# A change to a kernel

A Trainium2 kernel in Tile. Each change is traced through the code before it is run; then its result is given, and at the end why.

## The inputs

From the reference program:

~~~python
kernel_name = 'mk_cond_resid_d1_seqx_r4_d36b50'
def setup_inputs(seed: int=0):
    np.random.seed(seed)
    _w = jnp.asarray
    def _rec_inputs():
        import jax
        import jax.numpy as jnp
        _rk = jax.random.key(seed)
        x = -0.0005207 + 1.001 * jax.random.normal(jax.random.fold_in(_rk, 1), (8, 512, 256), jnp.float32)
        _lenS = 512 - jax.random.randint(jax.random.fold_in(_rk, 7), (8,), 0, max(1, 512 // 4) + 1, jnp.int32)
        _lenS2 = 512 - jax.random.randint(jax.random.fold_in(_rk, 8), (8,), 0, max(1, 512 // 4) + 1, jnp.int32)
        fside_Bx8_0 = jax.random.uniform(jax.random.fold_in(_rk, 11), (8, 8), jnp.float32, 0.0, 0.556406)
        condB_sharedgateprob = jax.random.uniform(jax.random.fold_in(_rk, 12), (8,), jnp.float32, 0.0, 0.794948)
        return (x, fside_Bx8_0, condB_sharedgateprob)
    x, fside_Bx8_0, condB_sharedgateprob = _rec_inputs()
    def _L0_cond_setup():
        import jax, jax.numpy as jnp
        import numpy as np
        E, B, S, D, F = (8, 2, 256, 256, 1024)
        key = jax.random.key(seed)
        ks = jax.random.split(key, 9)
        sc_d = 1.0 / np.sqrt(D)
        sc_f = 1.0 / np.sqrt(F)
        hidden_states = jax.random.normal(ks[0], (B, S, D), dtype=jnp.float32)
        gating_probs = jax.nn.softmax(jax.random.normal(ks[1], (B, E), dtype=jnp.float32), axis=-1)
        shared_gate_prob = jax.nn.sigmoid(jax.random.normal(ks[2], (B, 1), dtype=jnp.float32))
        Wg = jax.random.normal(ks[3], (E, D, F), dtype=jnp.float32) * sc_d
        Wu = jax.random.normal(ks[4], (E, D, F), dtype=jnp.float32) * sc_d
        Wd = jax.random.normal(ks[5], (E, F, D), dtype=jnp.float32) * sc_f
        Sg = jax.random.normal(ks[6], (D, F), dtype=jnp.float32) * sc_d
        Su = jax.random.normal(ks[7], (D, F), dtype=jnp.float32) * sc_d
        Sd = jax.random.normal(ks[8], (F, D), dtype=jnp.float32) * sc_f
        return {'hidden_states': hidden_states, 'gating_probs': gating_probs, 'shared_gate_prob': shared_gate_prob, 'Wg': Wg, 'Wu': Wu, 'Wd': Wd, 'Sg': Sg, 'Su': Su, 'Sd': Sd}
    _L0_cond_all = _L0_cond_setup()
    _L0_cond_in = {k: v for k, v in _L0_cond_all.items() if k in ('Wg', 'Wu', 'Wd', 'Sg', 'Su', 'Sd')}
    del _L0_cond_all
    return {'x': x, 'fside_Bx8_0': fside_Bx8_0, 'condB_sharedgateprob': condB_sharedgateprob, 'L0_cond_Wg': _L0_cond_in['Wg'], 'L0_cond_Wu': _L0_cond_in['Wu'], 'L0_cond_Wd': _L0_cond_in['Wd'], 'L0_cond_Sg': _L0_cond_in['Sg'], 'L0_cond_Su': _L0_cond_in['Su'], 'L0_cond_Sd': _L0_cond_in['Sd']}
~~~

## The kernel

This version passes the check below.

~~~python
from contextlib import ExitStack
import concourse.bass as bass
import concourse.tile as tile
from concourse import mybir
from concourse.bass import ts
from concourse.masks import make_identity
from concourse._compat import with_exitstack
F32 = mybir.dt.float32
AF = mybir.ActivationFunctionType
ALU = mybir.AluOpType
PSUM = bass.MemoryType.PSUM
@with_exitstack
def kernel_body(
    ctx: ExitStack,
    tc: tile.TileContext,
    x: bass.AP,
    gates: bass.AP,
    shared_gate: bass.AP,
    Wg: bass.AP,
    Wu: bass.AP,
    Wd: bass.AP,
    Sg: bass.AP,
    Su: bass.AP,
    Sd: bass.AP,
    out: bass.AP,
):
    nc = tc.nc
    B, S, D = x.shape
    E, _, F = Wg.shape
    P = 128
    HS = S // 2
    NT = S // P
    NE = E + 1
    NR = 4
    NH = B // NR
    C8 = (0.0, 0.5, -0.5, 1.0, -1.0, 2.0, -2.0, 4.0)
    CD = (0.0, 1.0, -1.0, 2.0)
    const = ctx.enter_context(tc.tile_pool(name="const", bufs=1))
    wpool = ctx.enter_context(tc.tile_pool(name="w", bufs=5))
    upool = ctx.enter_context(tc.tile_pool(name="u", bufs=4))
    fpool = ctx.enter_context(tc.tile_pool(name="wf", bufs=4))
    xpool = ctx.enter_context(tc.tile_pool(name="x4", bufs=4))
    vpool = ctx.enter_context(tc.tile_pool(name="v", bufs=3))
    pdpool = ctx.enter_context(tc.tile_pool(name="pd", bufs=4))
    hpool = ctx.enter_context(tc.tile_pool(name="h", bufs=5))
    sumpool = ctx.enter_context(tc.tile_pool(name="sum", bufs=9))
    tpool = ctx.enter_context(tc.tile_pool(name="t", bufs=1))
    apool = ctx.enter_context(tc.tile_pool(name="ap", bufs=1))
    vspool = ctx.enter_context(tc.tile_pool(name="vs", bufs=5))
    spool = ctx.enter_context(tc.tile_pool(name="s", bufs=3))
    dpool = ctx.enter_context(tc.tile_pool(name="d", bufs=5))
    udpool = ctx.enter_context(tc.tile_pool(name="ud", bufs=2))
    iopool = ctx.enter_context(tc.tile_pool(name="io", bufs=2))
    dram = ctx.enter_context(
        tc.tile_pool(name="dram", bufs=1, space=bass.MemoryType.DRAM)
    )
    ps_g = ctx.enter_context(tc.tile_pool(name="ps_g", bufs=3, space=PSUM))
    ps_o = ctx.enter_context(tc.tile_pool(name="ps_o", bufs=1, space=PSUM))
    ps_s = ctx.enter_context(tc.tile_pool(name="ps_s", bufs=1, space=PSUM))
    ident = const.tile([P, P], F32, name="ident")
    make_identity(nc, ident)
    gp = nc.gpsimd
    ve = nc.vector
    paced = [False]
    def behind_in_order(ins, name):
        tc.add_manual_dep(
            ins.ins, name,
            mybir.DependencyInfo(
                mybir.DependencyClass.NoSync, mybir.DependencyReason.DATA
            ),
        )
    def transfer(to, at):
        ins = nc.sync.dma_start(to, at)
        if paced[0]:
            traced = reversed(nc.cur_bb.bb.instructions)
            product = next(i for i in traced if i.engine == mybir.EngineType.PE)
            behind_in_order(ins, product.name)
    def mm(to, w, b, start):
        nc.tensor.matmul(to, w, b, start=start, stop=True, skip_group_check=True)
    def weights(e):
        return (Wg[e], Wu[e], Wd[e]) if e < E else (Sg, Su, Sd)
    coef = const.tile([P, NE, B], F32, name="coef")
    gt = const.tile([P, B, E], F32, name="gt")
    sgt = const.tile([P, B], F32, name="sgt")
    def load_gates():
        transfer(
            gt.rearrange("p b e -> p (b e)"),
            gates.rearrange("b e -> (b e)").partition_broadcast(P),
        )
        transfer(sgt, shared_gate.partition_broadcast(P))
    def make_coef():
        rest = const.tile([P, B], F32, name="rest")
        gp.tensor_scalar(rest, sgt, -1.0, 1.0, ALU.mult, ALU.add)
        for e in range(E):
            gp.tensor_tensor(coef[:, e, :], gt[:, :, e], rest, ALU.mult)
        gp.tensor_copy(coef[:, E, :], sgt)
    def new_po(name):
        return ps_o.tile([P, S], F32, tag="po", name=name)
    def new_stage(name):
        return ps_s.tile([P, S], F32, tag="st", name=name)
    def staged(name, at, c, shape=None):
        st = new_stage(name)
        to = st if shape is None else shape(st)
        if c == 1.0:
            nc.scalar.copy(to, at)
        else:
            nc.scalar.mul(to, at, c)
        return to
    def new_g(m, name):
        return ps_g.tile([P, S], F32, tag=f"g{m}", name=name)
    zero = const.tile([P, P], mybir.dt.bfloat16, name="zero")
    def touch(bank):
        nc.tensor.matmul(
            bank.rearrange("p (t d) -> p t d", t=NT), zero,
            zero.unsqueeze(1).to_broadcast([P, NT, P]), start=True, stop=True,
        )
    def touch_banks():
        banks = [
            pool.tile([P, S], F32, tag=tag, name=f"touch{tag}{k}")
            for pool, tag, n in (
                (ps_g, "g0", 3), (ps_g, "g1", 3), (ps_o, "po", 1)
            )
            for k in range(n)
        ]
        ve.memset(zero, 0.0)
        warm = const.tile([P, 1], F32, name="warm")
        nc.scalar.activation(warm, ident[:, 0:1], AF.Silu)
        for bank in banks:
            touch(bank)
    hub_dram, form_dram = {}, {}
    hub, raw_x = {}, {}
    def dram_tile(name, shape):
        return dram.tile(shape, F32, tag=name, name=name)
    def first_rows(rows):
        for b in range(NR):
            if b % 2 == 0:
                odd = iopool.tile([P, 2, S], F32, tag="io", name=f"xo{b}_0")
            A = apool.tile([P, S], F32, tag=f"accb{b}", name=f"xa{b}_0")
            B = odd[:, b % 2]
            raw_x[b] = A, B
            xv = hub[b] = apool.tile([P, S], F32, tag=f"accB{b}", name=f"xv{b}_0")
            for k in (1, 0):
                pt = (new_po if b % 2 and not k else lambda name: new_g(0, name))(f"ptx{b}_{k}")
                at = pt.rearrange("d (l t h) -> d t h l", l=4, h=32)
                for t in range(NT):
                    nc.tensor.transpose(at[:, t], rows[b][:, t, ts(k, P)], ident)
                nc.scalar.copy(raw_x[b][k], pt)
                if k == 1:
                    continue
                for s in range(2):
                    c = C8[2 * b + s]
                    if c == 0.0:
                        ve.tensor_copy(xv[:, ts(s, HS)], pt[:, ts(s, HS)])
                    else:
                        ve.scalar_tensor_tensor(
                            xv[:, ts(s, HS)], B[:, ts(s, HS)], -c,
                            pt[:, ts(s, HS)], ALU.mult, ALU.add,
                        )
            to = hub_dram[0, b] = dram_tile(f"xd0_{b}", [P, 2, S])
            transfer(to[:, 0], xv)
            transfer(to[:, 1], B)
            yield
    def first_forms():
        for b, b2, k in FORMS_0:
            i, js = (2 * b, (2 * b + 1,)) if b2 == b else (2 * b + k, (2 * b2, 2 * b2 + 1))
            n, name = len(js), f"f{b}{b2}{k}"
            v = vpool.tile([P, n, HS], F32, tag="v", name=f"v{name}")
            vb = xpool.tile([P, 2, n, HS], F32, tag="x4", name=f"vb{name}")
            def staged_x(r):
                st = new_stage(f"x{r}{name}")[:, : n * HS]
                return st.rearrange("p (j s) -> p j s", j=n)
            vi, vj = half(hub[b], i % 2), hub[b2].rearrange("p (j s) -> p j s", j=2)
            st = staged_x(0)
            nc.scalar.copy(st, vi.unsqueeze(1).to_broadcast([P, n, HS]))
            ve.tensor_tensor(v, st, vj[:, 2 - n :], ALU.subtract)
            for r in range(2):
                st = staged_x(1 + r)
                for q, j in enumerate(js):
                    d = C8[i] - C8[j]
                    nc.scalar.mul(
                        st[:, q], half(raw_x[b if r else b2][1], (i if r else j) % 2),
                        -d if r else d,
                    )
                ve.tensor_tensor(vb[:, r], st, v, ALU.subtract if r else ALU.add)
            at = form_dram[0, (b, b2, k)] = dram_tile(f"xf0_{b}{b2}{k}", [P, 3, n, HS])
            transfer(at[:, 0], v)
            transfer(at[:, 1:3], vb)
            yield
    class Unit:
        pass
    units = []
    for h in range(NH):
        for e in range(NE):
            u = Unit()
            u.n, u.h, u.e = len(units), h, e
            u.opens, u.closes = e == 0, e == NE - 1
            u.name = f"{h}_{e}"
            u.WR, u.WD, u.Pt, u.Dt, u.rows, u.cols, u.HB, u.X = ({} for _ in range(8))
            u.UD, u.V, u.S, u.at = {}, {}, {}, {}
            units.append(u)
    def half(t, s):
        return t[:, ts(s, HS)]
    def load_weights(u, b):
        t = u.WR[b] = wpool.tile([P, 2, 2, 2, P], F32, tag="w", name=f"w{u.name}_{b}")
        for m in range(2):
            transfer(
                t[:, m].rearrange("p k j f -> p k (j f)"),
                weights(u.e)[m][:, ts(b, 2 * P)].rearrange("(k p) f -> p k f", p=P),
            )
    def make_at(u, b):
        t = u.WR[b]
        first = 1 if C8[2 * b] == 0.0 else 0
        st = new_stage(f"at{u.name}_{b}").rearrange("p (m j f) -> p m j f", m=2, j=2)
        for j in range(first, 2):
            nc.scalar.mul(st[:, :, j], t[:, :, 0, j], C8[2 * b + j])
        at = t[:, :, 1]
        if u.n == 0 and b < NR - 1:
            at = fpool.tile([P, 2, 2, P], F32, tag="wf", name=f"at{b}_0")
            if first:
                nc.scalar.copy(at[:, :, 0], t[:, :, 1, 0])
        u.at[b] = at
        ve.tensor_tensor(at[:, :, first:], st[:, :, first:], t[:, :, 1, first:], ALU.add)
    def settle_at(u):
        for b in range(NR - 1):
            to = u.WR[b][:, :, 1]
            nc.scalar.copy(to, u.at[b])
            u.at[b] = to
    def load_d(u, b):
        t = u.WD[b] = dpool.tile([P, 2, D], F32, tag="wd", name=f"wd{u.name}_{b}")
        transfer(
            t,
            weights(u.e)[2][2 * b * P : (2 * b + 2) * P].rearrange("(c p) d -> p c d", p=P),
        )
    def make_ad(u, b):
        t = u.WD[b]
        if CD[b] != 0.0:
            st = staged(
                f"ad{u.name}_{b}", t[:, :, :P], CD[b],
                lambda st: st[:, : 2 * P].rearrange("p (c d) -> p c d", c=2),
            )
            ve.tensor_tensor(t[:, :, P:], st, t[:, :, P:], ALU.add)
    def form_d(u, b, b2):
        made = u.UD[b, b2] = udpool.tile(
            [P, 2, 3, P], F32, tag="ud", name=f"ud{u.name}_{b}{b2}"
        )
        U = made[:, :, 0]
        gp.tensor_tensor(U, u.WD[b][:, :, P:], u.WD[b2][:, :, P:], ALU.subtract)
        d = CD[b] - CD[b2]
        if d != 1.0:
            gp.tensor_scalar(U, U, 1.0 / d, 0.0, ALU.mult, ALU.add)
        for r, row in enumerate((b, b2)):
            gp.tensor_tensor(made[:, :, 1 + r], U, u.WD[row][:, :, :P], ALU.subtract)
    accs = [{} for _ in range(NH)]
    def tile_of(h, key):
        accs[h][key] = apool.tile(
            [P, S], F32, tag=f"acc{key[0]}{key[1]}", name=f"acc{key[0]}{key[1]}_{h}"
        )
        return accs[h][key]
    def put(h, key, bank, s):
        acc = accs[h]
        if key not in acc:
            if s == 1.0:
                nc.scalar.copy(tile_of(h, key), bank)
            else:
                nc.scalar.mul(tile_of(h, key), bank, s)
        elif s == 1.0:
            ve.tensor_add(acc[key], bank, acc[key])
        elif s == -1.0:
            ve.tensor_sub(acc[key], acc[key], bank)
        else:
            ve.scalar_tensor_tensor(acc[key], bank, s, acc[key], ALU.mult, ALU.add)
    takes = []
    def taken(ins):
        if takes:
            behind_in_order(ins, takes[-1])
        takes.append(ins.ins.name)
    class Task:
        def __init__(self, u, kind, b, b2=None, k=None):
            self.u, self.kind, self.b, self.b2, self.k = u, kind, b, b2, k
            self.plain = u.n == 0 and (b2 < NR - 1 if kind == "C" else kind == "S" and b < 3)
            self.name = f"{kind}{b}{'' if b2 is None else b2}{'' if k is None else k}_{u.name}"
            self.kept = kind == "H" and (u.n == 0 or u.n == 1 and b < 2)
            self.bank, self.other = {}, {}
            if kind == "C":
                self.i, self.js = 2 * b + k, (2 * b2, 2 * b2 + 1)
                self.key = b, b2, k
            elif kind == "S":
                self.i, self.js = 2 * b, (2 * b + 1,)
                self.key = b, b, 0
            self.w = P * len(self.js) if kind != "H" else 0
        def load(self):
            u = self.u
            if self.kind == "H":
                if not self.kept:
                    t = xpool.tile([P, 2, S], F32, tag="x4", name=f"xv{self.name}")
                    transfer(t, hub_dram[u.h, self.b])
                    self.xv = t[:, 0], t[:, 1]
                return
            if self.plain:
                return
            n = len(self.js)
            self.v = vpool.tile([P, n, HS], F32, tag="v", name=f"v{self.name}")
            self.vb = xpool.tile([P, 2, n, HS], F32, tag="x4", name=f"vb{self.name}")
            at = form_dram[u.h, self.key]
            transfer(self.v, at[:, 0])
            transfer(self.vb, at[:, 1:3])
        def form_u(self):
            u, n = self.u, len(self.js)
            if self.plain:
                return
            at_i = u.at[self.b][:, :, self.i % 2]
            t = self.U = upool.tile([P, 2, n, P], F32, tag="u", name=f"u{self.name}")
            st = new_stage(f"su{self.name}").rearrange("p (q m f) -> p m q f", m=2, q=2)
            for q, j in enumerate(self.js):
                d = C8[self.i] - C8[j]
                if d == 1.0:
                    nc.scalar.copy(st[:, :, q], at_i)
                else:
                    nc.scalar.mul(st[:, :, q], at_i, 1.0 / d)
            for q, j in enumerate(self.js):
                d = C8[self.i] - C8[j]
                at_j = u.at[j // 2][:, :, j % 2]
                ve.scalar_tensor_tensor(
                    t[:, :, q], at_j, -1.0 / d, st[:, :, q], ALU.mult, ALU.add
                )
        def form_w(self, r):
            u, n = self.u, len(self.js)
            if self.plain:
                return
            if n == 1:
                if r == 0:
                    t = self.Ws = fpool.tile([P, 2, 2, P], F32, tag="wf", name=f"w{self.name}")
                    gp.tensor_tensor(
                        t, self.U.to_broadcast([P, 2, 2, P]),
                        u.WR[self.b][:, :, 0], ALU.subtract,
                    )
                    self.W = t[:, :, 0:1], t[:, :, 1:2]
                return
            if r == 0:
                self.W = []
            t = fpool.tile([P, 2, 2, P], F32, tag="wf", name=f"w{self.name}_{r}")
            a_i = u.WR[self.b][:, :, 0, self.i % 2].unsqueeze(2).to_broadcast([P, 2, 2, P])
            gp.tensor_tensor(
                t, self.U, a_i if r == 0 else u.WR[self.b2][:, :, 0], ALU.subtract
            )
            self.W.append(t)
        def seed(self, m):
            if self.kind == "H":
                return
            u = self.u
            if self.kind == "S":
                if m == 0:
                    return
                bank = self.bank[0] = new_g(1, f"b{self.name}")
                if self.plain:
                    return
                p = u.Pt[self.b]
                bank = bank.rearrange("p (m s) -> p m s", m=2)
                nc.scalar.copy(bank, p[:, :, HS:])
                ve.tensor_sub(bank, bank, p[:, :, :HS])
                return
            bank = self.bank[m] = new_g(m, f"b{self.name}_{m}")
            if self.plain:
                return
            nc.scalar.copy(bank, u.Pt[self.b2][:, m])
            pi = u.Pt[self.b][:, m, ts(self.k, HS)]
            bank = bank.rearrange("p (j s) -> p j s", j=2)
            ve.tensor_sub(bank, bank, pi.unsqueeze(1).to_broadcast([P, 2, HS]))
        def alone(self):
            u, b = self.u, self.b
            self.seed(1)
            self.other[0] = new_g(1, f"o{self.name}")
            for k in (1, 0):
                for bank, s in ((self.bank[0], 0), (self.other[0], 1)):
                    for n in range(2):
                        mm(
                            half(bank, n), u.WR[b][:, n, k, 1 - s],
                            half(raw_x[b][k], s), n == 0 and k == 1,
                        )
            for r in range(2):
                self.stage2(1, r)
        def stage1(self, m):
            u = self.u
            if self.kind == "H":
                if self.kept:
                    self.xv = hub[self.b], raw_x[self.b][1]
                t, xv = u.WR[self.b], self.xv
                bank = self.bank[m] = new_g(m, f"b{self.name}_{m}")
                for j in range(2):
                    mm(half(bank, j), t[:, m, 0, j], half(xv[0], j), j == 0)
                if m == 0:
                    u.Pt[self.b] = pdpool.tile([P, 2, S], F32, tag="P", name=f"P{self.name}")
                    u.Dt[self.b] = pdpool.tile([P, 2, S], F32, tag="D", name=f"D{self.name}")
                nc.scalar.copy(u.Pt[self.b][:, m], bank)
            elif self.kind == "S":
                if m:
                    return
                bank = self.bank[0]
                for n in range(2):
                    if self.plain:
                        mm(
                            half(bank, n), u.WR[self.b][:, n, 0, 1],
                            half(raw_x[self.b][0], 0), n == 0,
                        )
                    else:
                        mm(half(bank, n), self.U[:, n, 0], self.v[:, 0], False)
            else:
                bank = self.bank[m]
                for q in range(2):
                    if self.plain:
                        mm(
                            half(bank, q), u.WR[self.b2][:, m, 0, q],
                            half(raw_x[self.b][0], self.k), q == 0,
                        )
                    else:
                        mm(half(bank, q), self.U[:, m, q], self.v[:, q], False)
        def take(self, m):
            if self.kind == "C":
                other = self.other[m] = new_g(m, f"o{self.name}_{m}")
                if not self.plain:
                    taken(ve.tensor_sub(other, self.u.Dt[self.b2][:, m], self.bank[m]))
            elif self.kind == "S" and m and not self.plain:
                bank, other = self.bank[0], self.other[0]
                taken(ve.tensor_sub(
                    other.rearrange("p (m s) -> p m s", m=2),
                    self.u.Dt[self.b][:, :, HS:],
                    bank.rearrange("p (m s) -> p m s", m=2),
                ))
        def silu(self, bank):
            s = spool.tile([P, S], F32, tag="sg", name=f"sg{self.name}_{nc.next_id() if False else len(sgs)}")
            sgs.append(0)
            nc.scalar.activation(s, bank, AF.Silu)
            return s
        def row(self):
            u, b = self.u, self.b
            if b not in u.rows:
                u.rows[b] = sumpool.tile([P, 2, S], F32, tag="sum", name=f"r{b}_{u.name}")
            return u.rows[b]
        def feature(self, to, s, row, bank):
            b = NR * self.u.h + row
            ve.scalar_tensor_tensor(
                to, s, coef[:, self.u.e, b : b + 1], bank, ALU.mult, ALU.mult
            )
        def stage2(self, m, r):
            u, b, b2 = self.u, self.b, self.b2
            if self.kind == "H":
                if r:
                    return
                t, xv, bank = u.WR[b], self.xv, self.bank[m]
                for j in range(2):
                    mm(half(bank, j), u.at[b][:, m, j], half(xv[1], j), False)
                if m == 0:
                    self.sg = self.silu(bank)
                else:
                    R = self.row()
                    diag = R.rearrange("p e (h s) -> p (e h) s", h=2)[:, 0:4:3]
                    self.feature(
                        diag, self.sg.rearrange("p (h s) -> p h s", h=2), b,
                        bank.rearrange("p (h s) -> p h s", h=2),
                    )
                nc.scalar.copy(u.Dt[b][:, m], bank)
            elif self.kind == "S":
                if m == 0:
                    return
                bank = self.other[0] if r == 0 else self.bank[0]
                for n in range(2):
                    if self is tasks[0]:
                        pass
                    elif self.plain:
                        for k in range(r, 2):
                            mm(
                                half(bank, n), u.WR[b][:, n, k, r],
                                half(raw_x[b][k], 1 - r), n == 0 and k == 0,
                            )
                    else:
                        mm(half(bank, n), self.W[r][:, n, 0], self.vb[:, r, 0], False)
                if r == 1 and not self.plain:
                    as2 = bank.rearrange("p (m s) -> p m s", m=2)
                    ve.tensor_add(as2, as2, u.Dt[b][:, :, :HS])
                s = spool.tile([P, S], F32, tag="sg", name=f"sg{self.name}_{r}")[:, :HS]
                nc.scalar.activation(s, half(bank, 0), AF.Silu)
                R = self.row()
                self.feature(half(R[:, r], 1 - r), s, b, half(bank, 1))
            else:
                bank = self.other[m] if r == 0 else self.bank[m]
                if self.plain and r == 0:
                    for k in range(2):
                        mm(bank, u.WR[b][:, m, k, self.k], raw_x[b2][k], k == 0)
                for q in range(2):
                    if not self.plain:
                        mm(half(bank, q), self.W[r][:, m, q], self.vb[:, r, q], False)
                    elif r == 1:
                        mm(
                            half(bank, q), u.WR[b2][:, m, 1, q],
                            half(raw_x[b][1], self.k), False,
                        )
                if r == 1 and not self.plain:
                    as2 = bank.rearrange("p (j s) -> p j s", j=2)
                    ve.tensor_add(
                        as2, as2,
                        u.Dt[b][:, m, ts(self.k, HS)].unsqueeze(1).to_broadcast([P, 2, HS]),
                    )
                if m == 0:
                    s = spool.tile([P, S], F32, tag="sg", name=f"sg{self.name}_{r}")
                    nc.scalar.activation(s, bank, AF.Silu)
                    self.other["s", r] = s
                    return
                s = self.other["s", r]
                for key in ((b, b2), (b2, b)):
                    if key not in u.HB:
                        u.HB[key] = hpool.tile(
                            [P, 2, S], F32, tag="h", name=f"h{key[0]}{key[1]}_{u.name}"
                        )
                if r == 0:
                    self.feature(u.HB[b, b2][:, self.k], s, b2, bank)
                else:
                    self.feature(
                        u.HB[b2, b][:, :, ts(self.k, HS)],
                        s.rearrange("p (j s) -> p j s", j=2), b,
                        bank.rearrange("p (j s) -> p j s", j=2),
                    )
        def finish(self):
            u, b, b2 = self.u, self.b, self.b2
            if self.kind != "C" or self.k == 0:
                return
            if last(u) and (b, b2) in PLAIN:
                return
            t = u.X[b, b2] = tpool.tile([P, 2, S], F32, tag="t", name=f"X{b}{b2}_{u.name}")
            for q in range(2):
                st = new_stage(f"sx{b}{b2}{q}_{u.name}")
                nc.scalar.copy(st, u.HB[b2, b][:, q])
                ve.tensor_sub(t[:, q], st, u.HB[b, b2][:, q])
            for what in (("c", b2, (b, b2)), ("c", b, (b2, b)), ("r", b, (b, b2)), ("r", b2, (b2, b))):
                sums.append((u, *what))
    sgs = []
    sums = []
    def add_sum():
        u, which, n, at = sums.pop(0)
        if which == "r":
            gp.tensor_tensor(u.rows[n], u.rows[n], u.HB[at], ALU.add)
            return
        first = n not in u.cols
        if first:
            u.cols[n] = sumpool.tile([P, 2, S], F32, tag="sum", name=f"c{n}_{u.name}")
        gp.tensor_tensor(
            u.cols[n], u.rows[n] if first else u.cols[n], u.HB[at], ALU.add
        )
    def flush_sums(u, n):
        while any(w is u and k == n for w, _, k, _ in sums):
            add_sum()
    kept = {}
    def keep(u, key):
        kept[u.h, key] = dram_tile(f"kept{u.h}{key[0]}{key[1]}", [P, S])
        transfer(kept[u.h, key], accs[u.h][key])
    def carried_dram(u, name, b, b2):
        key = u.h, (name, b, b2)
        if key not in kept:
            kept[key] = dram_tile(f"k{u.h}{name}{b}{b2}", [P, S])
        return kept[key]
    def load_carried(u, name, b, b2):
        n = f"{name}{b}{b2}_{u.name}"
        if last(u) and name == "R" and b2 == 3:
            t = wpool.tile([P, 2, S], F32, tag="w", name=n)[:, 0]
        elif last(u) and name == "R" and b == 1:
            t = dpool.tile([P, S], F32, tag="wd", name=n)
        else:
            t = vspool.tile([P, S], F32, tag="vs", name=n)
        u.V[name, b, b2] = t
        if not u.opens:
            transfer(t, carried_dram(u, name, b, b2))
    def last(u):
        return u.closes and u.h + 1 == NH
    def closing(u, b, b2):
        return last(u) and (b, b2) not in PLAIN
    def pair(u, b, b2):
        d = CD[b] - CD[b2]
        bank = {}
        def fill(name, added):
            bank[name] = new_po(f"{name}{b}{b2}_{u.name}")
            bank["clear", name] = u.opens or (added and not closing(u, b, b2))
            if not bank["clear", name]:
                nc.scalar.copy(bank[name], u.V[name, b, b2])
        def products(name, form, at):
            o, t = bank[name], u.V[name, b, b2]
            for n in range(2):
                mm(o, u.UD[b, b2][:, n, form], at()[:, n], bank["clear", name] and n == 0)
            if not closing(u, b, b2):
                if bank["clear", name] and not u.opens:
                    ve.tensor_add(t, o, t)
                else:
                    nc.scalar.copy(t, o)
                transfer(carried_dram(u, name, b, b2), t)
            elif name == "R":
                put(u.h, ("B", b2), o, d)
                nc.scalar.copy(t, o)
            elif name == "S":
                put(u.h, ("B", b), o, -d)
                ve.tensor_sub(u.V["R", b, b2], u.V["R", b, b2], o)
            else:
                ve.tensor_add(o, o, u.V["R", b, b2])
                put(u.h, ("b", b), o, 1.0)
                put(u.h, ("b", b2), o, -1.0)
        groups = (
            ("R", 1, lambda: u.HB[b, b2]), ("S", 2, lambda: u.HB[b2, b]),
            ("T", 0, lambda: u.X[b, b2]),
        )
        return [
            (lambda added, n=n: fill(n, added), lambda n=n, f=f, at=at: products(n, f, at))
            for n, f, at in groups
        ]
    def row_sums(u, b):
        acc, bank = accs[u.h], {}
        def fill(added, key):
            if key[0] == "b":
                flush_sums(u, b)
            other = last(u) and added and b != 1
            bank[key] = (new_stage if other else new_po)(f"{key[0]}{b}_{u.name}")
            bank["add"] = added and key in acc
            bank["full"] = key in acc and not added
            if bank["full"]:
                nc.scalar.copy(bank[key], acc[key])
        def products(key):
            po, at, from_ = bank[key], (u.rows, u.cols)[key[0] == "B"][b], P * (key[0] == "B")
            for n in range(2):
                mm(
                    po, u.WD[b][:, n, from_ : from_ + P], at[:, n],
                    not bank["full"] and n == 0,
                )
            if bank["add"]:
                ve.tensor_add(acc[key], po, acc[key])
            else:
                nc.scalar.copy(acc[key] if bank["full"] else tile_of(u.h, key), po)
            if u.closes and not last(u):
                keep(u, key)
        return [
            (lambda added, key=key: fill(added, key), lambda key=key: products(key))
            for key in (("b", b), ("B", b))
        ]
    def squares(a, b, q):
        return a[b].rearrange("s (k q d) -> q s k d", k=2, d=32)[q]
    def load_turned(to, b):
        at = x[b].rearrange("(c r t) d -> r t c d", r=32, t=NT)
        for k in (1, 0):
            for q in range(4):
                transfer(
                    to[:, k].rearrange("p (t c d) -> p t c d", t=NT, d=32)[ts(q, 32)],
                    at[:, :, :, ts(4 * k + q, 32)],
                )
                if q % 2:
                    yield
    def io_tile(name):
        return iopool.tile([P, 2, S], F32, tag="io", name=name)
    def prepare(h):
        for b in range(NR):
            to = hub_dram[h, b] = dram_tile(f"xd{h}_{b}", [P, 2, S])
            rows, both = io_tile(f"xin{b}_{h}"), io_tile(f"xt{b}_{h}")
            yield from load_turned(rows, NR * h + b)
            yield
            yield
            for k in (1, 0):
                ve.transpose(both[:, k], rows[:, k])
                yield
            first = 1 if C8[2 * b] == 0.0 else 0
            st = new_stage(f"sp{b}_{h}")
            for s in range(first, 2):
                nc.scalar.mul(st[:, ts(s, HS)], both[:, 1, ts(s, HS)], -C8[2 * b + s])
            at = slice(first * HS, S)
            ve.tensor_tensor(both[:, 0, at], st[:, at], both[:, 0, at], ALU.add)
            yield
            yield
            transfer(to, both)
            yield
        for b in range(NR):
            t = io_tile(f"sf{b}_{h}")
            transfer(t, hub_dram[h, b])
            yield
            yield
            d = C8[2 * b] - C8[2 * b + 1]
            v = t[:, 0, 0:HS]
            gp.tensor_tensor(v, v, t[:, 0, HS:], ALU.subtract)
            nc.scalar.mul(t[:, 1, HS:], t[:, 1, HS:], d)
            nc.scalar.mul(t[:, 1, :HS], t[:, 1, :HS], -d)
            yield
            gp.tensor_tensor(t[:, 1, HS:], t[:, 1, HS:], v, ALU.add)
            gp.tensor_tensor(t[:, 1, :HS], t[:, 1, :HS], v, ALU.subtract)
            yield
            to = form_dram[h, (b, b, 0)] = dram_tile(f"xf{h}_{b}{b}0", [P, 3, 1, HS])
            for n, at in enumerate((v, t[:, 1, HS:], t[:, 1, :HS])):
                transfer(to[:, n, 0], at)
            yield
        for b, b2 in PAIRS:
            for k in range(2):
                i, js = 2 * b + k, (2 * b2, 2 * b2 + 1)
                ti, tj = io_tile(f"fi{b}{b2}{k}_{h}"), io_tile(f"fj{b}{b2}{k}_{h}")
                transfer(tj, hub_dram[h, b2])
                yield
                for n in range(2):
                    transfer(
                        ti[:, :, ts(n, HS)], hub_dram[h, b][:, :, ts(k, HS)]
                    )
                yield
                yield
                v = ti[:, 0]
                gp.tensor_tensor(v, v, tj[:, 0], ALU.subtract)
                yield
                yield
                for r, t in enumerate((tj, ti)):
                    st = new_stage(f"f{r}{b}{b2}{k}_{h}")
                    for q, j in enumerate(js):
                        d = C8[i] - C8[j]
                        nc.scalar.mul(half(st, q), half(t[:, 1], q), -d if r else d)
                    ve.tensor_tensor(t[:, 1], st, v, ALU.subtract if r else ALU.add)
                    yield
                to = form_dram[h, (b, b2, k)] = dram_tile(f"xf{h}_{b}{b2}{k}", [P, 3, 2, HS])
                for n, at in enumerate((v, tj[:, 1], ti[:, 1])):
                    transfer(to[:, n], at.rearrange("p (j s) -> p j s", j=2))
                yield
    def close_rows(h):
        for i in range(NR):
            y = io_tile(f"y{i}_{h}")
            for r in range(2):
                transfer(y[:, r], kept[h, ("bB"[r], i)])
            yield
            for b, b2 in PAIRS:
                if i not in (b, b2):
                    continue
                s, d = 1.0 if i == b else -1.0, CD[b] - CD[b2]
                vs = io_tile(f"vs{i}_{b}{b2}_{h}")
                transfer(vs[:, 0], kept[h, ("T", b, b2)])
                transfer(vs[:, 1], kept[h, ("S", b, b2)])
                yield
                yield
                st = staged(f"c0{i}_{b}{b2}_{h}", vs[:, 1], 1.0)
                ve.tensor_sub(vs[:, 0], vs[:, 0], st)
                yield
                if i == b:
                    st = staged(f"c1{i}_{b}{b2}_{h}", vs[:, 1], -d)
                    ve.tensor_add(y[:, 1], st, y[:, 1])
                    yield
                transfer(vs[:, 1], kept[h, ("R", b, b2)])
                yield
                yield
                st = staged(f"c2{i}_{b}{b2}_{h}", vs[:, 1], 1.0)
                ve.tensor_add(vs[:, 0], st, vs[:, 0])
                yield
                if i == b2:
                    st = staged(f"c3{i}_{b}{b2}_{h}", vs[:, 1], d)
                    ve.tensor_add(y[:, 1], st, y[:, 1])
                    yield
                st = staged(f"c4{i}_{b}{b2}_{h}", vs[:, 0], s)
                ve.tensor_add(y[:, 0], st, y[:, 0])
                yield
            if CD[i] != 0.0:
                st = staged(f"c5{i}_{h}", y[:, 0], -CD[i])
                ve.tensor_add(y[:, 1], st, y[:, 1])
                yield
            t = io_tile(f"to{i}_{h}")
            for r in range(2):
                ve.transpose(t[:, r], y[:, r])
                yield
            xr = y.rearrange("p a (c d) -> p (a c) d", d=32).rearrange(
                "p (c k) d -> p c k d", k=2
            )
            for q in range(4):
                transfer(xr[ts(q, 32)], squares(x, NR * h + i, q))
                yield
            yield
            for r in range(2):
                gp.tensor_tensor(
                    xr[:, :, r], t[:, r].rearrange("p (c d) -> p c d", d=32), xr[:, :, r],
                    ALU.add,
                )
                yield
            for q in range(4):
                transfer(squares(out, NR * h + i, q), xr[ts(q, 32)])
                if q % 2:
                    yield
    def close_pairs(h):
        acc = accs[h]
        for b, b2 in PLAIN:
            d = CD[b] - CD[b2]
            t, u = io_tile(f"cp{b}{b2}_{h}"), io_tile(f"cq{b}{b2}_{h}")
            for at, name in ((t[:, 0], "R"), (t[:, 1], "S"), (u[:, 0], "T")):
                transfer(at, kept[h, (name, b, b2)])
            yield
            yield
            for row, at, s in ((b2, t[:, 0], d), (b, t[:, 1], -d)):
                if abs(s) != 1.0:
                    gp.tensor_scalar(u[:, 1], at, abs(s), 0.0, ALU.mult, ALU.add)
                    at = u[:, 1]
                gp.tensor_tensor(
                    acc["B", row], acc["B", row], at, ALU.add if s > 0 else ALU.subtract
                )
                yield
            gp.tensor_tensor(u[:, 0], u[:, 0], t[:, 1], ALU.subtract)
            gp.tensor_tensor(u[:, 0], u[:, 0], t[:, 0], ALU.add)
            yield
            gp.tensor_tensor(acc["b", b], acc["b", b], u[:, 0], ALU.add)
            gp.tensor_tensor(acc["b", b2], acc["b", b2], u[:, 0], ALU.subtract)
            yield
    backs, raws = {}, {}
    def load_back(b):
        t = backs[b] = pdpool.tile([P, NT, D], F32, tag="P", name=f"back{b}")
        transfer(t, x[NR * (NH - 1) + b].rearrange("(p t) d -> p t d", t=NT))
    def load_raw(u, bs):
        t = iopool.tile([P, 2, 2, D], F32, tag="io", name=f"raw{bs[0]}")
        for n, b in enumerate(bs):
            raws[b] = t[:, n]
            transfer(
                t[:, n],
                weights(u.e)[2][2 * b * P : (2 * b + 2) * P].rearrange(
                    "(c p) d -> p c d", p=P
                ),
            )
    def row_bank(b, c, t):
        return new_g((c + t) % 2, f"row{b}_{c}{t}").rearrange("p (t d) -> p t d", t=2)
    def add_plain(u, rows, b, c, i, ts_, first):
        for t in ts_:
            for n in range(2):
                nc.tensor.matmul(
                    rows[:, t], u.HB[i, b][:, n, ts(2 * c + t, P)], raws[i][:, n],
                    start=first and t == ts_[0] and n == 0, stop=True, skip_group_check=True,
                )
    def turn_back(b, rows, c, ts_, first):
        acc, back = accs[-1], backs[b]
        if CD[b] != 0.0 and c == 0:
            put(NH - 1, ("B", b), acc["b", b], -CD[b])
        for t in ts_:
            for r in range(2):
                nc.tensor.matmul(
                    rows[:, t, ts(r, P)], acc["bB"[r], b][:, ts(2 * c + t, P)], ident,
                    start=first and t == ts_[0] and r == 0, stop=True, is_transpose=True,
                    skip_group_check=True,
                )
        at = out[NR * (NH - 1) + b].rearrange("(p t) d -> p t d", t=NT)
        these, of = slice(2 * c + ts_[0], 2 * c + ts_[-1] + 1), slice(ts_[0], ts_[-1] + 1)
        ve.tensor_add(back[:, these], rows[:, of], back[:, these])
        transfer(at[:, these], back[:, these])
    PAIRS = ((0, 1), (0, 2), (1, 2), (0, 3), (1, 3), (2, 3))
    PLAIN = ((1, 3), (2, 3))
    FORMS_0 = (
        (0, 3, 0), (0, 3, 1), (3, 3, 0), (1, 3, 0), (1, 3, 1), (2, 3, 0), (2, 3, 1), (0, 0, 0),
        (0, 1, 0), (0, 1, 1), (0, 2, 0), (0, 2, 1), (1, 1, 0), (1, 2, 0), (1, 2, 1), (2, 2, 0),
    )
    FORM_STEPS = (*range(3, 14), 15, 17, 18, 20, 22)
    def unit_tasks(u, nxt):
        for what in "01a H2 01b S2 02a 02b 12a H3 12b S3 03a 03b +H0 13a +S0 13b +H1 23a +S1 23b".split():
            at = u
            if what[0] == "+":
                at, what = nxt, what[1:]
                if at is None:
                    continue
            if what[0] in "HS":
                yield Task(at, what[0], int(what[1]))
            else:
                yield Task(at, "C", int(what[0]), int(what[1]), "ab".index(what[2]))
    tasks = [Task(units[0], k, b) for k, b in (("S", 0), ("H", 0), ("S", 1), ("H", 1))]
    for u in units:
        nxt = units[u.n + 1] if u.n + 1 < len(units) else None
        tasks += unit_tasks(u, nxt)
    place = {t.name: n for n, t in enumerate(tasks)}
    LOAD, FORM = 2, 2
    before, form_at = {}, {}
    def at_step(n, what):
        before.setdefault(max(n, 0), []).append(what)
    for n, t in enumerate(tasks):
        u = t.u
        if t.kind == "H":
            if u.n or t.b > 2:
                at_step(n - 6, lambda u=u, t=t: load_weights(u, t.b))
            at_step(n - 3 if n > 3 else n, lambda u=u, t=t: make_at(u, t.b))
        at_step(n - LOAD, t.load)
        if t.kind != "H":
            form_at.setdefault(max(n - FORM, 0), []).append(t.form_u)
            at_step(n, lambda t=t: t.form_w(0))
            at_step(n, lambda t=t: t.form_w(1))
    at_step(place[f"C121_{units[0].name}"] + 2, lambda: settle_at(units[0]))
    DOWN = {
        4: "01", 5: "01", 6: "01", 8: "02", 9: "02", 10: "02 12", 11: "12", 12: "12",
        13: "03 03", 14: "03+", 15: "r0 r0", 17: "13 13", 18: "13+", 19: "r1 r1",
        21: "23", 22: "23 23", 23: "r2+", 24: "r2", 27: "r3", 28: "r3",
    }
    LAST = {
        4: "01", 5: "01", 6: "01", 7: "02", 8: "02", 9: ". 02", 10: ". 12", 11: "12", 12: "12", 13: "03 r1", 14: "03 r1", 15: "03 r2", 16: "r2 r0", 17: "r0 r3", 18: "r3",
    }
    FORM_D = {(0, 1): 2, (0, 2): 6, (1, 2): 8, (0, 3): 11, (1, 3): 15, (2, 3): 18}
    LOAD_D = (-5, -2, 2, 6)
    down_at = {}
    for u in units:
        base = place[f"C010_{u.name}"]
        streams = {}
        for what in ("r0", "r1", "r2", "r3", "01", "02", "12", "03", "13", "23"):
            streams[what] = (
                row_sums(u, int(what[1])) if what[0] == "r"
                else pair(u, int(what[0]), int(what[1]))
            )
        for n, groups in (LAST if last(u) else DOWN).items():
            for w in groups.split():
                if w == ".":
                    down_at.setdefault(base + n, []).append(
                        (False, lambda added: None, lambda: None)
                    )
                    continue
                added, w = w[-1] == "+", w.strip("+")
                down_at.setdefault(base + n, []).append((added, *streams[w].pop(0)))
                if w[0] != "r":
                    name = "TSR"[len(streams[w])]
                    at_step(
                        base + n - 2,
                        lambda u=u, name=name, w=w: load_carried(u, name, int(w[0]), int(w[1])),
                    )
        for (b, b2), n in FORM_D.items():
            if not (last(u) and (b, b2) in PLAIN):
                at_step(base + n, lambda u=u, b=b, b2=b2: form_d(u, b, b2))
        for b, n in enumerate(LOAD_D):
            at_step(base + n, lambda u=u, b=b: load_d(u, b))
            at_step(base + n + 2, lambda u=u, b=b: make_ad(u, b))
        if last(u):
            at_step(base + 13, lambda u=u: load_raw(u, (3, 1)))
            at_step(base + 14, lambda u=u: load_raw(u, (2,)))
            for b, n in enumerate((11, 13, 15, 15)):
                at_step(base + n, lambda b=b: load_back(b))
    HAND = {mybir.EngineType.PE, mybir.EngineType.Pool}
    by_hand = ExitStack()
    by_hand.enter_context(tc.manual_schedule(engines=HAND))
    at_start = ExitStack()
    at_start.enter_context(
        tc.manual_schedule(engines=HAND | {mybir.EngineType.DVE, mybir.EngineType.Activation})
    )
    touch_banks()
    rows = []
    for b in range(NR):
        t = hpool.tile([P, NT, D], F32, tag="h", name=f"xin{b}")
        transfer(t, x[b].rearrange("(p t) d -> p t d", t=NT))
        rows.append(t)
        if b < 3:
            load_weights(units[0], b)
        if b == 0:
            load_gates()
    first = first_rows(rows)
    next(first)
    make_coef()
    beginning = place[f"C010_{units[NE].name}"]
    ending = place[f"C010_{units[-1].name}"]
    aside = [first_forms(), prepare(1), close_rows(0), close_pairs(NH - 1)]
    for n in range(max(max(down_at), len(tasks)) + 1):
        nxt = tasks[n] if n < len(tasks) else None
        cur = tasks[n - 1] if 0 < n <= len(tasks) else None
        u = (cur or nxt or tasks[-1]).u
        for what in before.pop(n, ()):
            what()
        if n in (2, 3):
            next(first)
        if n == 2:
            at_start.close()
        if n == 0:
            nxt.alone()
            next(first)
            continue
        if n == 1:
            cur = None
        if n == 4:
            paced[0] = True
        ahead = tasks[n + 1] if n + 1 < len(tasks) else None
        groups = down_at.get(n, [])
        if len(groups) > 2:
            raise ValueError(n)
        if groups:
            groups[0][1](groups[0][0])
        same = cur and cur.kind == "S"
        for m in range(2):
            def group():
                for _, _, products in groups[m : m + 1]:
                    products()
                    for _, fill, _ in groups[m + 1 :]:
                        fill(True)
            if same and not m:
                group()
            if nxt:
                nxt.stage1(m)
            if same and m:
                group()
            if cur:
                cur.stage2(m, 0)
            if not same:
                group()
            if m and nxt and nxt.kind == "S":
                nxt.other[0] = new_g(1, f"o{nxt.name}")
            if ahead:
                ahead.seed(m)
            if cur:
                cur.stage2(m, 1)
            if nxt:
                nxt.take(m)
            if m == 0:
                for form in form_at.pop(n, ()):
                    form()
            if sums:
                add_sum()
            if m and cur:
                cur.finish()
            if m and n in FORM_STEPS:
                next(aside[0])
            elif m and n > FORM_STEPS[-1] and not beginning <= n < beginning + 9:
                k = 1 if n < beginning else 2 if n < ending else 3
                next(aside[k], None)
        if n == ending - 1:
            for _ in aside[2]:
                pass
        if u.closes and u.h + 1 < NH and cur and cur.name.startswith("C23"):
            for _ in aside[1]:
                pass
    u = units[-1]
    plain = {
        b: [i for i in range(NR) if (min(i, b), max(i, b)) in PLAIN] for b in range(NR)
    }
    for b in range(NR):
        for c in range(2):
            for t in ((0,), (1,)) if b == NR - 1 and c else ((0, 1),):
                rows = row_bank(b, c, t[0])
                for n, i in enumerate(plain[b]):
                    add_plain(u, rows, b, c, i, t, n == 0)
                turn_back(b, rows, c, t, not plain[b])
    by_hand.close()
_INS = [
    "x",
    "fside_Bx8_0",
    "condB_sharedgateprob",
    "L0_cond_Wg",
    "L0_cond_Wu",
    "L0_cond_Wd",
    "L0_cond_Sg",
    "L0_cond_Su",
    "L0_cond_Sd",
]
_OUTS = [((8, 512, 256), "float32")]
def kernel(**inputs):
    import numpy as _np
    import concourse.bacc as _bacc
    import concourse.tile as _tile
    from concourse import mybir as _mybir
    from concourse.bass_utils import run_bass_kernel_spmd as _run
    nc = _bacc.Bacc("TRN2", target_bir_lowering=False, num_devices=1)
    arrays, args = {}, []
    for name in _INS:
        a = _np.ascontiguousarray(inputs[name])
        arrays[f"in_{name}_dram"] = a
        args.append(nc.dram_tensor(f"in_{name}_dram", a.shape, _mybir.dt.from_np(a.dtype), kind="ExternalInput").ap())
    for i, (shape, dtype) in enumerate(_OUTS):
        dt = _mybir.dt.from_np(_np.dtype(dtype))
        args.append(nc.dram_tensor(f"out_{i}_dram", shape, dt, kind="ExternalOutput").ap())
    with _tile.TileContext(nc) as tc:
        kernel_body(tc, *args)
    r = _run(nc, [arrays], core_ids=[0])
    got = tuple(r.results[0][f"out_{i}_dram"] for i in range(len(_OUTS)))
    return got[0]
~~~

## The check

Each version is built for the chip and then run in the instruction-level simulator with its race detector on. The run must end, and the outputs must be finite and agree with the reference within bounds. A version can fail by a data race, a semaphore race, a deadlock, NaN or inf, wrong values, a read of memory that it has not written, or a refusal by the build. The simulator fills memory that was never written with NaN and refuses most reads of bytes that still belong to an earlier tile. Tile gives a tile its slot at its first write; tiles of one tag take their slots in the order in which the code first writes them, while other ready work may be reordered; a deadlock over slots is found when the kernel is built.

## Change 1, to the kernel above

~~~diff
--- before.py
+++ after.py
@@ -642,12 +642,10 @@
         at = x[b].rearrange("(c r t) d -> r t c d", r=32, t=NT)
         for k in (1, 0):
             for q in range(4):
-                transfer(
+                yield transfer(
                     to[:, k].rearrange("p (t c d) -> p t c d", t=NT, d=32)[ts(q, 32)],
                     at[:, :, :, ts(4 * k + q, 32)],
                 )
-                if q % 2:
-                    yield
     def io_tile(name):
         return iopool.tile([P, 2, S], F32, tag="io", name=name)
     def prepare(h):
@@ -693,7 +691,6 @@
                 i, js = 2 * b + k, (2 * b2, 2 * b2 + 1)
                 ti, tj = io_tile(f"fi{b}{b2}{k}_{h}"), io_tile(f"fj{b}{b2}{k}_{h}")
                 transfer(tj, hub_dram[h, b2])
-                yield
                 for n in range(2):
                     transfer(
                         ti[:, :, ts(n, HS)], hub_dram[h, b][:, :, ts(k, HS)]
@@ -920,13 +917,9 @@
             at_step(base + 14, lambda u=u: load_raw(u, (2,)))
             for b, n in enumerate((11, 13, 15, 15)):
                 at_step(base + n, lambda b=b: load_back(b))
-    HAND = {mybir.EngineType.PE, mybir.EngineType.Pool}
+    HAND = {mybir.EngineType.PE, mybir.EngineType.Pool, mybir.EngineType.Activation, mybir.EngineType.DVE}
     by_hand = ExitStack()
     by_hand.enter_context(tc.manual_schedule(engines=HAND))
-    at_start = ExitStack()
-    at_start.enter_context(
-        tc.manual_schedule(engines=HAND | {mybir.EngineType.DVE, mybir.EngineType.Activation})
-    )
     touch_banks()
     rows = []
     for b in range(NR):
@@ -951,8 +944,6 @@
             what()
         if n in (2, 3):
             next(first)
-        if n == 2:
-            at_start.close()
         if n == 0:
             nxt.alone()
             next(first)
~~~

### Trace

1. Diff inventory, in order.
 - `load_turned`: `yield transfer(...)` pauses after each of 8 transfers, where the old code paused after every second one. It touches the `io` tiles and the source `x[b]`.
 - `prepare`: one `yield` is removed between the `tj` load and the `ti` loads, in each of 12 pair forms (tag `io`).
 - `HAND` gains Activation and DVE, and `at_start` is removed. Those two engines now keep traced order for the whole kernel, where before they kept it only to n == 2. This touches every tag whose slot an ACT or DVE write takes: `st`, `po`, `g0`/`g1`, `t`, `h`, `P`, `D`, `wf`, `sum`.
 - `at_start.close()` is removed.

2. Generator syntax. `transfer` returns None, so each yield gives None, and `yield from` and `next` ignore the value. Eight transfers are still issued for each b.

3. Does `prepare` still register its DRAM tiles in time?
 - Old yields: 4·(4+2+2+2+1) = 44, 4·5 = 20 and 12·8 = 96, which make 160.
 - New yields: 4·15 = 60, 20 and 12·7 = 84, which make 164.
 - `next(aside[1])` runs from n = 23. Unit k has its C010 at 4+20k, so `beginning` = 184.
 - Unit 8's C230 sits at 181, so the drain `for _ in aside[1]: pass` runs at n = 182.
 - Before that drain, the loads for unit 9 are H0 at 174, S0 at 176, H1 at 178, S1 at 180 and C010 at 182.
 - C010 needs `form_dram[1, (0,1,0)]`, which is set by about the 87th resume, near n = 110. Later keys are read at 184 or after. No key is missing, so this closes.

4. `io` slots (2). `prepare` begins at n = 23. The earlier tiles `xo2_0` and `xo0_0` are last read by the form (2,2,0) at step 22 and by the kept H1 of unit 1 at step 21. In the pair forms only `ti` and `tj` are live, and removing a pause does not reorder their writes. The st tile of each form is consumed before the next yield. This closes.

5. The question for the `HAND` hunk is whether an ACT or DVE write needs a slot that is released only by something traced later. If that later work needs ACT or DVE behind the blocked write, the instructions form a cycle.
 - `g0`/`g1` (3): at half m, cur.bank, cur.other and nxt.bank are live. `cur.stage2(m, 0)` frees other before `ahead.seed(m)`, and `cur.stage2(m, 1)` frees bank before `nxt.take(m)`. This closes.
 - `D` (4): H0 of unit 1 first writes `u.Dt` in stage2 at n = 17. The old `Dt[0]` is last read at n = 16 by C031. This closes.
 - `h` (5): pair 12 first writes at base+7. Pair 01 is released by its R and S products (base+4, base+5) and its sums. This closes.

6. `wf` (4) in unit 0. `at0`, `at1` and `at2` are live, and S3's tile makes four at n = 13. At n = 14 the `form_w` calls of C030 are traced before `settle_at`, because the latter was appended after the task loop. Pool therefore waits for ACT copies traced later. Nothing on ACT between them needs those `form_w` outputs, so per-engine order alone gives no cycle here.

7. `t` (`tpool`, bufs=1) holds `u.X[b, b2]`. X is written by DVE in `finish` of the k = 1 task and read by PE in the T product, the third group of each pair. Offsets from base in an ordinary unit are 01a 0, H2 1, 01b 2, S2 3, 02a 4, 02b 5, 12a 6, H3 7, 12b 8 and S3 9.
 - X02 is written when cur = 02b, at base+6. X01's T product is at base+6, in group m = 0, before that `finish`. This is in order.
 - X12 is written when cur = 12b, at the end of base+9. `DOWN` gives 02 at 8, 9 and 10, so R is at base+8, S at base+9 and T at base+10.
 - X12's first write is thus traced before the read that frees X02's only slot. DVE must wait there for a PE product traced one step later.

8. Does that wait resolve? The `finish` lines are, for q in 0, 1: `st = new_stage(...)`, `nc.scalar.copy(st, u.HB[b2, b][:, q])`, `ve.tensor_sub(t[:, q], st, u.HB[b, b2][:, q])`.
 - With q = 0, ACT fills the single `st` slot, and DVE's subtract waits for the `t` slot.
 - With q = 1, ACT's copy into a new `st` tile needs the slot held until the q = 0 subtract has read it. ACT waits on DVE.
 - At base+10, `groups[0][1](groups[0][0])` runs `fill(False)` for T02. It sets `bank["clear", name] = u.opens or (added and not closing(u, b, b2))`.

9. Unit 0 (base 4, n = 14). `u.opens` is true, so the fill emits no copy. T02's matmuls start their own bank. They need `UD[0,2]`, formed at base+6 by Pool, and X02. PE has no earlier traced work waiting on the blocked engines: S3 is cur, so `if same and not m: group()` puts T02 first. X02 is released and both waits end. The `settle_at` wait of step 6 clears afterwards.

10. Unit 1 (base 24). X12 is traced at the end of n = 33 and T02 at n = 34. `u.opens` is false and added is False, since "02" carries no "+". `clear` is False, so `nc.scalar.copy(bank[name], u.V[name, b, b2])` is emitted on ACT, after the q = 1 stage copy of n = 33. The T02 matmul accumulates onto that copy, so it must follow it. The chain is:
 - the DVE subtract for X12 waits for X02's slot;
 - X02's slot waits for PE's T02 product;
 - T02 waits for ACT's fill copy;
 - the fill copy is behind ACT's q = 1 stage copy;
 - that stage copy waits for `st`, held until the DVE subtract.
 
 This is a closed cycle. In the earlier version ACT was outside `HAND` past n == 2. The fill copy touches `po`, not `st`, and could go ahead of the stage copy, so the cycle was absent.

11. Could another path break the cycle? `tpool` has one slot, `ps_s` has one slot, and no alternative engine is named: the copies are `nc.scalar` and the subtract is `ve`. The `po` bank before T02 (S02) is evacuated at base+9 before `finish`, so it is no way out and no extra block. The pattern repeats in later ordinary units that do not open a half.

12. Weighing. The yield changes are harmless by the counts in steps 3 and 4. The fixed order of ACT and DVE meets a cycle over the `t` and `st` slots in unit 1, on every schedule that keeps traced order per engine. A slot cycle is found when the kernel is built, before any value is computed. The forecast is a deadlock.

Verdict before the run: it deadlocks (chance of passing: 3 in 100).

### Result

The version deadlocked.

~~~text
DeadlockException: Deadlock detected!
Tile sx121_0_1_1998 (needed by I-1999, InstTensorCopy from kernel.py::531) is waiting for a slot of tag 'st' of pool 'ps_s' (bufs=1); all of that tag's slots are held by sx120_0_1_1995.
Tile X12_0_1_1994 (needed by I-1997, InstTensorTensor from kernel.py::532) is waiting for a slot of tag 't' of pool 't' (bufs=1); all of that tag's slots are held by X02_0_1_1826.
Tile wC031_0_1_1_2054 (needed by I-2055, InstTensorTensor from kernel.py::343) is waiting for a slot of tag 'wf' of pool 'wf' (bufs=4); all of that tag's slots are held by wC030_0_1_0_2002, wC030_0_1_1_2004, wC031_0_1_0_2052, wS3_0_1_1945.
If the tiles on a line above must be live at the same time, raise bufs= for their tag or give some of them another tag.
  line 1043, in kernel: with _tile.TileContext(nc) as tc:
~~~

## Trying a fix

Steps 7 to 10 already found this fault. `X12_0_1` waits for `t`, held by `X02_0_1`; `sx121_0_1` waits for `st`, held by `sx120_0_1`, ahead of T02's fill copy. The `wf` line is Pool stuck behind the same stop. Step 9 of `DOWN` must also take T02, before `finish`.

~~~diff
--- before.py
+++ after.py
@@ -874,5 +874,5 @@
     at_step(place[f"C121_{units[0].name}"] + 2, lambda: settle_at(units[0]))
     DOWN = {
-        4: "01", 5: "01", 6: "01", 8: "02", 9: "02", 10: "02 12", 11: "12", 12: "12",
+        4: "01", 5: "01", 6: "01", 8: "02", 9: "02 02", 10: ". 12", 11: "12", 12: "12",
         13: "03 03", 14: "03+", 15: "r0 r0", 17: "13 13", 18: "13+", 19: "r1 r1",
         21: "23", 22: "23 23", 23: "r2+", 24: "r2", 27: "r3", 28: "r3",
~~~

T02 is now traced in half m = 1 of base+9, ahead of the `finish` that writes X12, and the other X tiles already follow their predecessor's T product. The dot keeps R12 in its place. T02 becomes an added group: it clears `po`, and DVE adds the carried tile. Its load moves to base+7, with at most four of five `vs` slots live. The remaining risk is another slot cycle under four fixed engines, in the second half. Chance of passing: 85 in 100.

The patched version passed the check.

The run confirms that four fixed engines build and pass with T02 one step earlier; it was not run on a chip. The patch cures the fault and keeps the whole change. Step base+9 now carries two groups and base+10 one. "must also take T02" is too strong: `finish` could be called after the group at base+10. "DVE adds the carried tile" is false where `u.opens`: Activation copies there. Neither yield hunk was tested alone.

## Why change 1 failed

The deciding rule is from "The check": tiles of one tag are first written in code order, while other ready work may be reordered. That `manual_schedule` withholds this freedom from its engines is read from the code and fits the message. Before the change, the fill, which touches `po` and not `st`, could pass the blocked stage copy, because Activation was free after n == 2.

On a chip. The build stops while the instructions are being ordered, so no program exists and nothing reaches a chip.

The trace in hindsight. The trace's forecast of a deadlock was right. Steps 7, 8 and 10 decided it. The counts of step 3 hold too: 20 tasks per unit after 4 initial ones, 160 old and 164 new yields, and the drain at 182.

One detail of step 1 is false: its list of "every tag" leaves out `sg`, `u`, `vs`, `v`, `x4`, the `acc` tags and `io`, whose tiles are also first written by Activation or DVE in places. The cycle does not rest on it. The failing run bears out step 9, since unit `0_0` got through. The trace did not foresee the `wf` line in unit `0_1`, which follows from the same stall.

Step 11's "repeats in later ordinary units" was not run, because the build stopped first. The patched version passes with the `settle_at` order of step 6 and the yield changes of steps 3 and 4 in place, so neither brought a second fault there.

To carry over. When an engine is added to `manual_schedule`, take each tile whose first write is traced before the last reader of the tile whose slot it needs. Check whether that reader is itself held up by the waiting write, or needs anything traced later on an engine that the write holds up, directly or through another tag, as here through `st`.
